# A change to a kernel

A Trainium2 kernel in raw Bass. Each change is traced through the code before it is run; then its result is given, and at the end why.

## The inputs

The reference program's inputs, by name, type and shape:

~~~text
x: float32 [4, 1024, 256]
ctx_1024: float32 [4, 154, 256]
g_xattn: float32 [1]
g_ffn: float32 [1]
L0_xattn_w_sim: float32 [768]
L0_xattn_b_sim: float32 [1]
L0_xattn_W_qv: float32 [1024, 256]
L0_xattn_b_qv: float32 [256]
L0_ffn_w_gate: float32 [768, 256]
L0_ffn_w_up: float32 [768, 256]
L0_ffn_w_down: float32 [256, 768]
~~~

## The kernel

This version passes the check below. Parts that the changes do not touch are left out, as marked.

~~~python
from contextlib import ExitStack
import concourse.bass as bass
from concourse import mybir
from concourse.alu_op_type import AluOpType as ALU
F32 = mybir.dt.float32
F32R = mybir.dt.float32r
F16 = mybir.dt.float16
BF16 = mybir.dt.bfloat16
I16 = mybir.dt.int16
U16 = mybir.dt.uint16
I32 = mybir.dt.int32
ACT = mybir.ActivationFunctionType
AX = mybir.AxisListType
# ... lines 14 to 16 left out
B, S, D = 4, 1024, 256
J = 154
JP = J // 2
FF = 768
KD = D // P
KF = FF // P
TOK = B * S
TB = S // P
# ... lines 25 to 27 left out
NU = 2 * KF
CH = 512
NC = TOK // CH
CD = 256
# ... lines 32 to 41 left out
def build(nc, x, ctx, g_xattn, g_ffn, w_sim, b_sim, w_qv, b_qv, w_gate, w_up, w_down, out):
# ... lines 43 to 71 left out
    def col(n=1):
        used[0] += n
        assert used[0] <= COLS
        return cols[:, used[0] - n:used[0]]
    hid = place(copy_of(r_hid), "hid", [P, KF, TOK], F32)
# ... lines 77 to 95 left out
    oq = place(copy_of(r_tmp), "oq", [P, 2, KF, CD], I16)
    a = copy_of(r_x)
    oh = place(a, "oh", [P, 2, KF, CD], F16)
    ol = place(a, "ol", [P, 2, KF, CD], F16)
    xo = place([r_wg[0], r_wu[1]], "xo", [P, SLOTS, CD // P, D], F32)
    a = copy_of(r_sgn)
    yT = place(a, "yT", [P, KD, TOK], F32)
    xqi = place(a, "xqi", [P, 2, KD, CH], I16)
# ... lines 104 to 106 left out
    xa = place(a, "xa", [P, B * TB, D], F32)
# ... lines 108 to 129 left out
    yb = place(a, "yb", [P, 2, 2, D], F32)
# ... lines 131 to 133 left out
    wdiag = place(a, "wdiag", [P, P], F32)
    ones = place(a, "ones", [P, P], F32)
    st = place(a, "st", [P, 2, 6], F32)
    mv = col(4 * TB).rearrange("p (b t s) -> p b t s", b=2, s=2)
# ... lines 138 to 144 stand in the diff
    gmx, umx, pmx, omx = col(NU + 3), col(NU), col(NU), col(NU + 1)
    c_m1, c_ngm, c_es, c_rs, c_hc = col(), col(), col(), col(), col(KD)
    c_t2 = col(2)
    c_tx, c_tf = c_t2[:, 0:1], c_t2[:, 1:2]
    c_g3, c_pid = col(3), col()
    c_bs = c_g3[:, 2:3]
    c_sm, c_sa, c_pw, c_wt, c_dn = col(), col(), col(), col(), col(3)
    c_loc, c_all = col(5), col(5)
    c_sx, c_ix, c_kg, c_kgq, c_ku, c_kuq = (col() for _ in range(6))
    c_sg, c_rg, c_cg, c_kp, c_kpq = (col() for _ in range(5))
    c_su, c_ru, c_cu, c_sp, c_rp, c_cp = (col() for _ in range(6))
    c_ko, c_koq, c_so, c_ro, c_co, c_ft, c_fin = (col() for _ in range(7))
    ps = [nc.alloc_psum_tensor(f"ps{i}", [P, 4, 512], F32) for i in range(2)]
# ... lines 158 to 166 left out
    with ExitStack() as stack:
        def sem(name):
            return stack.enter_context(nc.semaphore(name))
        x0_in = [sem(f"x0_in{i}") for i in range(NP)]
        xr_in = [sem(f"xr_in{i}") for i in range(1, B)]
        cx_in = [sem(f"cx_in{i}") for i in range(B)]
        small_in, wsim_in, wqv_in = sem("small_in"), sem("wsim_in"), sem("wqv_in")
        wffn_in = [sem(f"wffn_in{i}") for i in range(3)]
        x1_out = sem("x1_out")
        xo_in = [sem(f"xo_in{i}") for i in range(SLOTS)]
        out_out = [sem(f"out_out{i}") for i in range(SLOTS)]
        iota_rdy, pid_ps, pid_rdy, ident_rdy, mhalf_rdy, ones_rdy, rows_ps, tanh_rdy, bs_rdy, w2b_rdy = map(
            sem, ("iota_rdy", "pid_ps", "pid_rdy", "ident_rdy", "mhalf_rdy", "ones_rdy", "rows_ps", "tanh_rdy", "bs_rdy", "w2b_rdy"))
        wcol_ps, wcol_rdy, txb_rdy = map(sem, ("wcol_ps", "wcol_rdy", "txb_rdy"))
        bn_done, mv_done, vp_done, rstd_rdy, nmr_rdy, hv_rdy, ha_norm_rdy, xb_rdy = map(
            sem, ("bn_done", "mv_done", "vp_done", "rstd_rdy", "nmr_rdy", "hv_rdy", "ha_norm_rdy", "xb_rdy"))
        cxT_ps, cxT_rdy, cbi_ps, cbi_rdy, cp_rdy = map(
            sem, ("cxT_ps", "cxT_rdy", "cbi_ps", "cbi_rdy", "cp_rdy"))
        hT_ps, hT_rdy, sc_ps, nm_rdy, exp_rdy, ri_rdy, a_rdy = map(
            sem, ("hT_ps", "hT_rdy", "sc_ps", "nm_rdy", "exp_rdy", "ri_rdy", "a_rdy"))
        at_ps, aT_rdy, hq_ps, hqT_rdy, pr_rdy = map(sem, ("at_ps", "aT_rdy", "hq_ps", "hqT_rdy", "pr_rdy"))
        m1_rdy, diag_rdy, m_ps, ngm_rdy, eb_rdy, ha_rdy, hp_rdy, hsum_rdy, hs_rdy, hc_ps, crs_rdy, hc_rdy, we_rdy = map(
            sem, ("m1_rdy", "diag_rdy", "m_ps", "ngm_rdy", "eb_rdy", "ha_rdy", "hp_rdy", "hsum_rdy", "hs_rdy", "hc_ps", "crs_rdy",
# ... lines 190 to 201 stand in the diff
        half_free = [sem("half0_free"), sem("half1_free")]
        gbank_ps, ubank0_ps, ubank_ps, aubank_rdy = map(sem, ("gbank_ps", "ubank0_ps", "ubank_ps", "aubank_rdy"))
        gqv_rdy, gqa_rdy, gqp_rdy, sqv_rdy, sqp_rdy = map(sem, ("gqv_rdy", "gqa_rdy", "gqp_rdy", "sqv_rdy", "sqp_rdy"))
        ag_rdy, sig_rdy, p_rdy, pq_rdy, au_rdy, o_rdy = map(
            sem, ("ag_rdy", "sig_rdy", "p_rdy", "pq_rdy", "au_rdy", "o_rdy"))
        oq0_rdy, oqs0_rdy, oh0_rdy, dnl_ps, finl_rdy, outl_out = map(
            sem, ("oq0_rdy", "oqs0_rdy", "oh0_rdy", "dnl_ps", "finl_rdy", "outl_out"))
        oqa_rdy, sgn_rdy, oqs_rdy, oh_rdy, os_rdy, dn_ps, fin_rdy = map(
            sem, ("oqa_rdy", "sgn_rdy", "oqs_rdy", "oh_rdy", "os_rdy", "dn_ps", "fin_rdy"))
        passed = sem("passed")
# ... lines 212 to 216 left out
        def bank_of(q):
            return slice(q * CH, (q + 1) * CH)
        def ps_half(hf):
            return ps[hf][:].rearrange("p a n -> p (a n)")
        LAG = 7
        N = B * NP
# ... lines 223 to 229 stand in the diff
        TURNS = [(0, 0), (0, 1), (0, 2), (1, 0), (1, 1), (1, 2), (2, 0), (2, 1), (2, 2)]
        TURN_AT = {19: (0, 1, 2), 20: (3, 4, 5), 21: (6, 7, 8)}
        L = N - 1
        w_banks = [hT_bank, s_bank, a_bank]
# ... lines 234 to 243 left out
        def down_ps(par):
            return ps[0][:, par * (CD // P):(par + 1) * (CD // P), 0:D]
        def ge(eng, s, n):
            if not isinstance(n, int) or n > 0:
                eng.wait_ge(s, n)
# ... lines 249 to 256 left out
        def _(sp):
            for s in range(NP):
                sp.dma_start(xa[:, 2 * s:2 * s + 2, :], x_v[:, 2 * s:2 * s + 2, :]).then_inc(x0_in[s], 16)
# ... lines 260 to 263 left out
            for b in range(1, B):
                sp.dma_start(xa[:, b * TB:(b + 1) * TB, :], x_v[:, b * TB:(b + 1) * TB, :]).then_inc(xr_in[b - 1], 16)
            for b in range(2, B):
# ... lines 267 to 272 left out
            for b in range(B):
                sp.wait_ge(x1_rdy, b * NP + NP)
                sp.dma_start(x1_v[:, b * TB:(b + 1) * TB, :], xa[:, b * TB:(b + 1) * TB, :]).then_inc(x1_out, 16)
            sp.wait_ge(x1_out, 16 * B)
# ... lines 277 to 299 left out
        def _(pool):
            pool.memset(mhalf, -0.5).then_inc(mhalf_rdy, 1)
            def row_std(n):
                pool.wait_ge(vp_done, n + 1)
                q = slice((2 * n) % (2 * TB), (2 * n) % (2 * TB) + 2)
# ... lines 305 to 312 stand in the diff
            def weight_q(m, i):
                if i == 0:
                    pool.wait_ge(wri_rdy, m + 1)
                n = slice(i * NB // 2, (i + 1) * NB // 2)
                wm = wr[:, m, :].rearrange("p (n k) -> p n k", k=QB)[:, n, :]
                pool.tensor_tensor(wm, wm, wri[:, m % 2, n].unsqueeze(2).broadcast_to([P, NB // 2, QB]), ALU.mult).then_inc(wq_rdy, 1)
            def weight_n(m):
                pool.wait_ge(wqf_rdy, m + 1)
                wm = wr[:, m, :].rearrange("p (n k) -> p n k", k=QB)
                pool.tensor_tensor(wm, wm, wsc[:, m % 2].unsqueeze(2).broadcast_to([P, NB, QB]), ALU.mult).then_inc(wn_rdy, 1)
            def row_weigh(b):
                par = b % 2
                pool.wait_ge(eb_rdy, b + 1)
                for t in range(TB // 2, TB):
                    i_ = pool.tensor_scalar(h[:, par, t, :], h[:, par, t, :], eb[:, t:t + 1], 1.0, ALU.mult, ALU.mult)
                i_.then_inc(hp_rdy, 1)
            def row_pair(b):
                par = b % 2
                pool.wait_ge(hp_rdy, b + 1)
                pool.tensor_tensor(h[:, par, 4:6, :], h[:, par, 4:6, :], h[:, par, 6:8, :], ALU.add).then_inc(hsum_rdy, 1)
# ... lines 333 to 340 left out
            def bias_x(n):
                wait_h(pool, n)
                if n == 0:
                    pool.wait_ge(txb_rdy, 1)
                x_ = xa[:, 2 * n:2 * n + 2, :]
                pool.tensor_tensor(x_, x_, txb[:].unsqueeze(1).broadcast_to([P, 2, D]), ALU.add).then_inc(xb_rdy, 1)
            pool.wait_ge(mhalf_rdy, 1)
            for n in range(NP):
                row_std(n)
            for m in range(N + LAG):
                b, s = m // NP, m % NP
# ... lines 352 to 380 stand in the diff
                pool.wait_ge(loc_rdy, n)
                pool.partition_all_reduce(c_all[:, n:n + 1], c_loc[:, n:n + 1], P, RMAX).then_inc(all_rdy, 1)
            def gate_int(u):
                pool.tensor_scalar(half_of(gq, u), half_of(hid, u), c_cg, 1.0, ALU.mult, ALU.mult).then_inc(gqp_rdy, 1)
            def sigmoid_int(u):
                pool.wait_ge(sig_rdy, u + 1)
                pool.wait_ge(p_rdy, u)
                pool.tensor_scalar(sq[0][:], half_of(hid, u), 65536.0, 1.0, ALU.mult, ALU.mult).then_inc(sqp_rdy, 1)
            over_all(1)
            pool.wait_ge(scales, 2)
# ... lines 391 to 399 left out
        def _(pe):
            def turn_context(b):
                pe.wait_ge(cx_in[b], 16)
                ge(pe, ngm_rdy, b - 1)
                ge(pe, hc_rdy, b - 2)
                ge(pe, cbi_rdy, b)
# ... lines 406 to 410 left out
            def context_bias(b):
                pe.wait_ge(cxT_rdy, b + 1)
                ge(pe, hc_rdy, b - 1)
# ... lines 414 to 416 left out
            def turn_h(n):
                b, s, par = place_of(n)
                wait_h(pe, n)
                ge(pe, hT_rdy, n)
# ... lines 421 to 425 left out
            def score(n):
# ... lines 427 to 429 left out
                ge(pe, nm_rdy, n)
                if n in W_AT:
                    pe.wait_ge(wall_rdy, W_AT.index(n) + 1)
# ... lines 433 to 455 left out
            def project(n, largest_of=None):
# ... lines 457 to 459 left out
                for t in range(2):
# ... lines 461 to 472 left out
                    if n == L:
                        mm.then_inc(l_f_ps, 1)
# ... lines 475 to 498 left out
            def turn_y(n):
                pe.wait_ge(y_rdy, n + 1)
# ... lines 501 to 505 left out
                tr.then_inc(yT_ps, 1)
            def turn_y_last(t):
                pe.wait_ge(l_y_rdy, t + 1)
                ge(pe, yT_rdy, L)
                for d in range(KD):
                    tr = pe.transpose((y_bank if t == 0 else hq_bank)[:, d * P:(d + 1) * P],
                                      yb[:, L % 2, t, d * P:(d + 1) * P], ident[:])
                tr.then_inc(l_yT_ps, 1)
            def keep_warm(n):
                for i in range(n):
                    pe.matmul(f_bank[0], wgh[:, 0, 0:P], wgl[:, 0, 0:CH], start=True, stop=True)
            def batch_max(b):
                pe.wait_ge(diag_rdy, b + 1)
                pe.wait_ge(cbi_rdy, min(b + 2, B))
                pe.matmul(m_bank[:, 0:P], ones[:], diag[:], start=True, stop=True).then_inc(m_ps, 1)
            def batch_cols(b):
                pe.wait_ge(hs_rdy, b + 1)
                pe.wait_ge(cxT_rdy, min(b + 3, B))
                for d in range(KD):
                    pe.matmul(m_bank[:, HC + d:HC + d + 1], h[:, b % 2, 0, d * P:(d + 1) * P], ones[:, 0:1], start=True, stop=True)
                pe.matmul(m_bank[:, HC + KD:HC + KD + 1], ones[:], c_es, start=True, stop=True).then_inc(hc_ps, 1)
            def weight_max(m):
                pe.wait_ge(wdiag_rdy, m + 1)
                pe.wait_ge(nm_rdy, min(W_AT[m], N))
# ... lines 530 to 558 left out
            pe.wait_ge(w2b_rdy, KD)
            context_bias(0)
            for m in range(N + LAG):
                b, s = m // NP, m % NP
# ... lines 563 to 572 stand in the diff
                    project_first(b - 1)
                if m < N:
                    turn_h(m)
                if s == 3 and b + 1 < B:
                    turn_context(b + 1)
                if 1 <= m < N:
# ... lines 579 to 586 stand in the diff
                    attend(m - 3)
                if LAG < m:
                    turn_y(m - LAG - 1)
                if s == 3 and b + 1 < B:
                    context_bias(b + 1)
                if LAG <= m and late:
                    project_rest(b - 1)
                if m in W_AT:
                    weight_max(W_AT.index(m))
                for i in TURN_AT.get(m, ()):
                    turn_w(i)
            pe.wait_ge(x1_rdy, L)
# ... lines 599 to 604 left out
            pe.wait_ge(hc_rdy, B)
            pe.matmul(m_bank[:, 0:P], ones[:], diag[:], start=True, stop=True).then_inc(ym_ps, 1)
            keep_warm(10)
            def hidden_unit(k, hf, wh, wl, done, first, bank_ps=None):
                pe.wait_ge(half_free[hf], k + 1 + done)
                for q in range(4):
                    c = 4 * hf + q
                    n = slice(c * CH, (c + 1) * CH)
# ... lines 613 to 636 left out
            def down(c, par):
                pe.wait_ge(oh_rdy, c + 1)
                ge(pe, fin_rdy, c - 1)
# ... lines 640 to 689 left out
        def _(act):
# ... lines 691 to 697 left out
            def norm_x(n):
                b, s, par = place_of(n)
                act.wait_ge(nmr_rdy, n - NF + 1)
                ge(act, hc_ps, b - 1)
                for t in range(2 * s, 2 * s + 2):
                    c = par * TB + t
                    a_ = act.activation(h[:, par, t, :], xa[:, b * TB + t, :], ACT.Identity,
                                        bias=nmr[:, c:c + 1], scale=rstd[:, c:c + 1])
                a_.then_inc(ha_norm_rdy, 1)
            def turned_h(n):
                b, s, par = place_of(n)
                act.wait_ge(hT_ps, n + 1)
                ge(act, f_ps, n - 2 * NP + 1)
                act.activation(hT[:, par, :, s * PT:(s + 1) * PT], hT_bank.rearrange("p (d n) -> p d n", d=KD),
                               ACT.Copy).then_inc(hT_rdy, 1)
            def exps(n):
                b, s, par = place_of(n)
                act.wait_ge(nm_rdy, n + 1)
                for t in range(2):
                    c = par * TB + 2 * s + t
                    a_ = act.activation(sc[:, n % 3, t, :], sc[:, n % 3, t, :], ACT.Exp, bias=nm[:, c:c + 1], scale=-1.0,
                                        accum_out=rs[:, c:c + 1])
                a_.then_inc(exp_rdy, 1)
            def normed(n):
                b, s, par = place_of(n)
                act.wait_ge(ri_rdy, n + 1)
                for t in range(2):
                    c = par * TB + 2 * s + t
                    a_ = act.activation(sc[:, n % 3, t, :], sc[:, n % 3, t, :], ACT.Copy, scale=ri[:, c:c + 1])
                a_.then_inc(a_rdy, 1)
            def turned_a(n):
                b, s, par = place_of(n)
                act.wait_ge(at_ps, n + 1)
                ge(act, hq_ps, n - 2)
                act.activation(aT[0:JP, n % 3, :, :],
                               a_bank[0:JP, :].rearrange("p (k n) -> p k n", k=2), ACT.Copy).then_inc(aT_rdy, 1)
            def attended(n):
                b, s, par = place_of(n)
                act.wait_ge(hq_ps, n + 1)
# ... lines 737 to 747 stand in the diff
                    y_ = act.activation(yT[:, :, at:at + P], (y_bank if t == 0 else hq_bank)[:, 0:D].rearrange("p (d n) -> p d n", d=KD),
                                        ACT.Copy)
                y_.then_inc(yT_rdy, 1)
            def turned_context(b):
                act.wait_ge(cxT_ps, b + 1)
                ge(act, cbi_ps, b)
                act.activation(cxT[:], m_bank[:, 0:2 * J].rearrange("p (d j) -> p d j", d=KD), ACT.Copy).then_inc(cxT_rdy, 1)
            def context_k(b):
                act.wait_ge(cxT_rdy, b + 1)
                ge(act, sc_ps, NP * (b - 1))
                for d in range(KD):
                    a_ = act.activation(cp[:, b % 2, d, :], cxT[:, d, :], ACT.Identity, bias=wcol[:, d:d + 1],
                                        scale=wcol[:, 2 * KD + d:2 * KD + d + 1])
                a_.then_inc(cp_rdy, 1)
            def batch_exp(b):
                c = (b % 2) * TB
                act.wait_ge(ngm_rdy, b + 1)
                ge(act, hc_ps, b)
                act.activation(eb, nm[:, c:c + TB], ACT.Exp, bias=c_ngm, scale=-1.0, accum_out=c_es).then_inc(eb_rdy, 1)
            def row_weigh(b):
                act.wait_ge(eb_rdy, b + 1)
                for t in range(TB // 2):
                    a_ = act.activation(h[:, b % 2, t, :], h[:, b % 2, t, :], ACT.Copy, scale=eb[:, t:t + 1])
                a_.then_inc(ha_rdy, 1)
            def weight_f(m):
                act.wait_ge(wqi_rdy, m + 1)
                act.activation(wr[:, m, :], wqi[:], ACT.Copy).then_inc(wqf_rdy, 1)
            def turned_w(i):
                m, q = TURNS[i]
                act.wait_ge(wt_ps, i + 1)
                act.activation(w_part(m, q, 0), w_seen(m, q), ACT.Copy).then_inc(wth_rdy, 1)
            turned_context(0)
            act.wait_ge(wcol_rdy, 1)
# ... lines 781 to 799 stand in the diff
                if 3 <= m <= N + 2:
                    attended(m - 3)
                if 1 <= m <= N:
# ... lines 803 to 809 stand in the diff
                if s == 3 and b + 1 < B:
                    context_k(b + 1)
                if m in VALUES_AT:
                    weight_f(VALUES_AT.index(m))
                for i in TURN_AT.get(m, ()):
# ... lines 815 to 822 stand in the diff
            act.wait_ge(x1_out, 16 * B)
            with act.Fori(0, KF - 1) as k:
                for hf in range(2):
                    act.wait_ge(unit_ps, k * 2 + hf + 1)
                    act.activation(unit(hid, k, hf), ps_half(hf), ACT.Copy).then_inc(half_free[hf], 1)
            act.preload_act_table(ACT.Sigmoid)
            act.wait_ge(gm_done, NU - 1)
            act.activation(half_of(hid, NU - 2), ps_half(0), ACT.Copy).then_inc(half_free[0], 1)
            for q in range(4):
                act.wait_ge(gm_done, NU + q)
                a_ = act.activation(half_of(hid, NU - 1)[:, bank_of(q)], ps[1][:, q, :], ACT.Copy)
            a_.then_inc(half_free[1], 1)
            act.wait_ge(scales, 2)
            def gate_int(u):
                act.activation(half_of(gq, u), half_of(hid, u), ACT.Copy, scale=c_cg).then_inc(gqa_rdy, 1)
            def gate_sigmoid(u):
# ... lines 839 to 845 left out
                act.activation(half_of(hid, u), half_of(gq, u), ACT.Sigmoid, scale=c_sg).then_inc(sig_rdy, 1)
            def gate_abs(u):
                ge(act, p_rdy, u - 1)
                act.activation(ag[:, u % 2, :], half_of(gq, u), ACT.Abs).then_inc(ag_rdy, 1)
            act.activation(ag[:, 0, :], half_of(hid, 0), ACT.Abs, scale=c_cg).then_inc(ag_rdy, 1)
# ... lines 851 to 856 left out
            def first_up(u):
                act.wait_ge(scales, 3)
                act.wait_ge(unit_ps, 2 * NU + u + 1)
                act.wait_ge(p_rdy, NU - 1 + u)
                act.activation(au[:, u, :], ps_half(u), ACT.Abs, scale=c_cu).then_inc(au_rdy, 1)
            def product_int(k, hf):
                ge(act, o_rdy, k * 2 + hf - 1)
                act.activation(pq[hf][:], unit(hid, k, hf), ACT.Copy, scale=c_cp).then_inc(pq_rdy, 1)
            def up_int(k, hf):
                act.wait_ge(unit_ps, 2 * NU + k * 2 + hf + 1)
                plain(act)
                act.activation(au[:, hf, :], ps_half(hf), ACT.Abs, scale=c_cu).then_inc(au_rdy, 1)
            first_up(0)
            act.wait_ge(scales, 4)
            act.activation(pq[0][:], half_of(hid, 0), ACT.Copy, scale=c_cp).then_inc(pq_rdy, 1)
            first_up(1)
            act.activation(pq[1][:], half_of(hid, 1), ACT.Copy, scale=c_cp).then_inc(pq_rdy, 1)
# ... lines 874 to 878 left out
            for q in range(4):
                act.wait_ge(ubank0_ps if q < 3 else unit_ps, q + 1 if q < 3 else 3 * NU - 1)
                a_ = act.activation(au[:, 0, bank_of(q)], ps[0][:, q, :], ACT.Abs, scale=c_cu)
            a_.then_inc(au_rdy, 1)
            product_int(KF - 1, 1)
            for q in range(4):
                act.wait_ge(ubank_ps if q < 3 else unit_ps, q + 1 if q < 3 else 3 * NU)
                act.activation(au[:, 1, bank_of(q)], ps[1][:, q, :], ACT.Abs,
                               scale=c_cu).then_inc(aubank_rdy if q < 3 else au_rdy, 1)
            def gate_sign(c):
                sg = gq[:, :, ds(c * CD, CD)].bitcast(BF16)
                act.activation(sg, sg, ACT.Sign).then_inc(sgn_rdy, 1)
            act.wait_ge(half_free[0], 3 * KF + 1)
            gate_sign(0)
            gate_sign(1)
            act.wait_ge(scales, 5)
# ... lines 895 to 901 stand in the diff
                product_q(i, i % 2)
                gate_sign(i + 1)
            with act.Fori(1, ND // SLOTS - 1) as g:
# ... lines 905 to 912 left out
        def _(dve):
            done = [0]
            def link(ins):
                done[0] += 1
                ins.then_inc(chain, 1)
                dve.wait_ge(chain, done[0])
            def stats(n):
                b, s, par = place_of(n)
                for t in range(2 * s, 2 * s + 2):
                    dve.bn_stats(st[:, t % 2, :], xa[:, b * TB + t, :]).then_inc(bn_done, 1)
# ... lines 923 to 929 left out
            def norm_x(n):
                b, s, par = place_of(n)
                dve.wait_ge(rstd_rdy, n + 1)
                for t in range(2 * s, 2 * s + 2):
                    c = par * TB + t
                    i_ = dve.tensor_scalar(h[:, par, t, :], xa[:, b * TB + t, :], mv[:, par, t, 0:1], rstd[:, c:c + 1],
                                           ALU.subtract, ALU.mult)
                i_.then_inc(hv_rdy, 1)
# ... lines 938 to 945 left out
            def scored(n):
# ... lines 947 to 950 left out
                ge(dve, at_ps, n - 2)
                for t in range(2):
                    c = par * TB + 2 * s + t
                    i_ = dve.tensor_tensor_reduce(sc[:, n % 3, t, :], s_bank[:, t * J:(t + 1) * J], cbi[:, par, :], -1.0,
                                                  3.4e38, ALU.add, ALU.min, nm[:, c:c + 1])
                i_.then_inc(nm_rdy, 1)
            def normed(n):
                b, s, par = place_of(n)
                c = par * TB + 2 * s
                dve.wait_ge(exp_rdy, n + 1)
                dve.reciprocal(ri[:, c:c + 2], rs[:, c:c + 2]).then_inc(ri_rdy, 1)
            def attended(n):
# ... lines 963 to 966 left out
                ge(dve, f_ps, n - 2 * NP + 1)
                dve.tensor_tensor(prT[:, par, :, q], hqT[:, par, :, q], hT[:, par, :, q], ALU.mult).then_inc(pr_rdy, 1)
            def residual(n):
# ... lines 970 to 972 left out
                x_ = xa[:, g:g + 2, :]
# ... lines 974 to 976 left out
                for t in range(2):
                    i_ = dve.bn_stats(st[:, t, :], xa[:, g + t, :])
                i_.then_inc(bn2_done, 1)
                dve.wait_ge(bn2_done, n + 1)
                for t in range(2):
# ... lines 982 to 996 stand in the diff
                    dve.wait_ge(l_f_ps, t + 1)
                    i_ = dve.scalar_tensor_tensor(x_, last_f(t), c_tx, x_, ALU.mult, ALU.add)
                    i_.then_inc(l_x1_rdy if t == 0 else x1_rdy, 1)
                    dve.wait_ge(l_x1_rdy if t == 0 else x1_rdy, 1 if t == 0 else N)
                    dve.bn_stats(st[:, t, :], x_).then_inc(l_bn_done, 1)
                    dve.wait_ge(l_bn_done, t + 1)
# ... lines 1003 to 1023 stand in the diff
                                  apply_absolute_value=True).then_inc(ym_done, 1)
            def batch_max(b):
                c = (b % 2) * TB
                dve.wait_ge(nm_rdy, b * NP + NP)
                dve.tensor_reduce(c_m1, nm[:, c:c + TB], AX.X, ALU.min).then_inc(m1_rdy, 1)
                dve.wait_ge(m1_rdy, b + 1)
                dve.tensor_scalar(diag[:], ident[:], c_m1, None, ALU.mult).then_inc(diag_rdy, 1)
            def batch_shift(b):
                dve.wait_ge(m_ps, b + 1)
                dve.tensor_reduce(c_ngm, m_bank[:, 0:P], AX.X, ALU.min).then_inc(ngm_rdy, 1)
            def summary(b):
                dve.wait_ge(hc_ps, b + 1)
                dve.reciprocal(c_rs, m_bank[:, HC + KD:HC + KD + 1]).then_inc(crs_rdy, 1)
                dve.wait_ge(crs_rdy, b + 1)
                dve.tensor_scalar(c_hc, m_bank[:, HC:HC + KD], c_rs, None, ALU.mult).then_inc(hc_rdy, 1)
                dve.wait_ge(hc_rdy, b + 1)
                ge(dve, f_ps, NP * (b - 1))
                if b == 0:
                    dve.wait_ge(wqv_in, 16)
                for d in range(KD):
                    i_ = dve.scalar_tensor_tensor(we[:, b % 2, d, :], wv[:, 3 * KD + d, :], c_hc[:, d:d + 1], wv[:, d, :],
                                                  ALU.mult, ALU.add)
                i_.then_inc(we_rdy, 1)
# ... lines 1047 to 1050 left out
            def ulink(i, ins):
                ins.then_inc(uchain, 1)
                dve.wait_ge(uchain, i + 1)
            def weight_scales(m):
                dve.wait_ge(wffn_in[m], 16)
                ge(dve, wn_rdy, m - 1)
                ws, wi = wsc[:, m % 2], wri[:, m % 2]
                wlink(WS * m, dve.tensor_reduce(ws, wr[:, m, :].rearrange("p (n k) -> p n k", k=QB),
                                              AX.X, ALU.max, apply_absolute_value=True))
                wlink(WS * m + 1, dve.tensor_scalar(ws, ws, 1.0 / 7.0, EPS, ALU.mult, ALU.max))
                wlink(WS * m + 2, dve.tensor_reduce(c_sm, ws, AX.X, ALU.max))
                ge(dve, wm_ps, m)
                dve.tensor_scalar(wdiag[:], ident[:], c_sm, None, ALU.mult).then_inc(wdiag_rdy, 1)
                dve.reciprocal(wi, ws).then_inc(wri_rdy, 1)
            def weight_unit(m):
                dve.wait_ge(wm_ps, m + 1)
                dve.tensor_reduce(c_sa, s_bank[:, 3 * P:4 * P], AX.X, ALU.max).then_inc(wall_rdy, 1)
# ... lines 1068 to 1075 left out
            def weight_part(i):
                m, q = TURNS[i]
                dve.wait_ge(wth_rdy, i + 1)
                dve.tensor_tensor(w_part(m, q, 1), w_seen(m, q), w_part(m, q, 0), ALU.subtract).then_inc(wt_rdy, 1)
# ... lines 1080 to 1107 left out
            stats(3)
            norm_x(2)
            dve.wait_ge(tanh_rdy, 1)
            dve.tensor_scalar(txb[:], f_bank[1][:, 0:D], c_tx, None, ALU.mult).then_inc(txb_rdy, 1)
# ... lines 1112 to 1127 stand in the diff
                    norm_x(m + 1)
                if NF <= m + 1 < N:
                    row_shift(m + 1)
                if s == 0 and 1 <= b < B:
# ... lines 1132 to 1146 stand in the diff
                    stats(m + 3)
                if 1 <= m < N:
# ... lines 1149 to 1164 stand in the diff
                if LAG <= m and late:
                    residual(m - LAG)
                for i in TURN_AT.get(m, ()):
                    if i < 8:
                        weight_part(i)
            last_y()
            def largest(n, counts, m):
                dve.wait_ge(*counts)
                dve.tensor_reduce(c_loc[:, n:n + 1], m, AX.X, ALU.max).then_inc(loc_rdy, 1)
            def overall(n):
                dve.wait_ge(all_rdy, n)
                return c_all[:, n:n + 1]
# ... lines 1177 to 1188 stand in the diff
                    dve.tensor_scalar(c_ku, c_sx, c_dn[:, 1:2], None, ALU.mult).then_inc(half_free[1], 1)
                n = slice(c * CH, (c + 1) * CH)
                if c == 0:
                    for d in range(KD):
                        dve.wait_ge(xqi0_rdy if d == 0 else xqi_rdy, 1)
                        dve.tensor_copy(xh[:, d, n], xqi[:, 0, d]).then_inc(xh0_rdy if d == 0 else xh_rdy, 1)
                    dve.wait_ge(xh0_rdy, 1)
                else:
                    dve.wait_ge(xqi_rdy, c + 1)
                    dve.tensor_copy(xh[:, :, n], xqi[:, c % 2]).then_inc(xh_rdy, 1)
                dve.wait_ge(xh_rdy, c + 1)
                dve.tensor_tensor(xl[:, :, n], xqi[:, c % 2], xh[:, :, n], ALU.subtract).then_inc(xq_rdy, 1)
# ... lines 1201 to 1204 left out
            link(dve.tensor_scalar(c_ft, c_tf, c_dn[:, 2:3], None, ALU.mult))
            with dve.Fori(0, KF - 1) as k:
                for hf in range(2):
                    dve.wait_ge(half_free[hf], k + 2)
                    dve.tensor_reduce(gmx[:, ds(k * 2 + hf, 1)], unit(hid, k, hf), AX.X, ALU.max,
                                      apply_absolute_value=True).then_inc(gm_done, 1)
            dve.wait_ge(unit_ps, NU - 1)
            dve.tensor_reduce(gmx[:, NU - 2:NU - 1], ps_half(0), AX.X, ALU.max, apply_absolute_value=True).then_inc(gm_done, 1)
            for q in range(4):
                dve.wait_ge(gbank_ps if q < 3 else unit_ps, q + 1 if q < 3 else NU)
                dve.tensor_reduce(gmx[:, NU - 1 + q:NU + q], ps[1][:, q, :], AX.X, ALU.max,
                                  apply_absolute_value=True).then_inc(gm_done, 1)
            largest(1, (gm_done, NU + 3), gmx)
            v = overall(1)
            link(dve.tensor_scalar(c_sg, v, c_kgq, EPS, ALU.mult, ALU.max))
            link(dve.reciprocal(c_rg, c_sg))
            dve.tensor_scalar(c_cg, c_rg, c_kg, None, ALU.mult).then_inc(scales, 1)
            dve.wait_ge(scales, 2)
            dve.wait_ge(half_free[0], 2)
            dve.tensor_scalar(half_of(gq, 0), half_of(hid, 0), c_cg, None, ALU.mult).then_inc(gqv_rdy, 1)
            link(dve.tensor_scalar(c_kp, c_sg, 1.0 / 65536.0, None, ALU.mult))
            link(dve.tensor_scalar(c_kpq, c_kp, 1.0 / QMAX, None, ALU.mult))
            def up_max(u):
                dve.wait_ge(unit_ps, NU + u + 1)
                dve.tensor_reduce(umx[:, u:u + 1], ps_half(u % 2), AX.X, ALU.max,
                                  apply_absolute_value=True).then_inc(half_free[u % 2], 1)
            def sigmoid_int(u):
                dve.wait_ge(sig_rdy, u + 1)
                ge(dve, p_rdy, u - 1)
                dve.tensor_scalar(sq[u % 2][:], half_of(hid, u), 65536.0, None, ALU.mult).then_inc(sqv_rdy, 1)
            def gated_max(u):
# ... lines 1236 to 1240 left out
                dve.tensor_tensor_reduce(half_of(hid, u), ag[:, u % 2, :], sq[u % 2][:], 1.0, 0.0,
                                         ALU.mult, ALU.max, pmx[:, u:u + 1]).then_inc(p_rdy, 1)
            for u in range(NU):
# ... lines 1244 to 1249 left out
                if u == NU - 1:
# ... lines 1251 to 1253 left out
                    dve.tensor_scalar(c_cu, c_ru, c_ku, None, ALU.mult).then_inc(scales, 1)
# ... lines 1255 to 1267 left out
            def last_product_max(part):
# ... lines 1269 to 1273 left out
                dve.tensor_tensor_reduce(half_of(hid, NU - 1)[:, n], pq[1][:, n], au[:, 1, n], 1.0, 0.0,
                                         ALU.mult, ALU.max, omx[:, NU - 1 + part:NU + part]).then_inc(o_rdy, 1)
            v = overall(3)
            link(dve.tensor_scalar(c_sp, v, c_kpq, EPS, ALU.mult, ALU.max))
            link(dve.reciprocal(c_rp, c_sp))
            dve.tensor_scalar(c_cp, c_rp, c_kp, None, ALU.mult).then_inc(scales, 1)
            for u in range(NU - 1):
                product_sign(u)
                if u == 0:
                    link(dve.tensor_scalar(c_ko, c_su, c_sp, None, ALU.mult))
                    link(dve.tensor_scalar(c_koq, c_ko, 1.0 / QMAX, None, ALU.mult))
# ... lines 1285 to 1289 left out
            link(dve.tensor_scalar(c_so, v, c_koq, EPS, ALU.mult, ALU.max))
            link(dve.reciprocal(c_ro, c_so))
            dve.tensor_scalar(c_co, c_ro, c_ko, None, ALU.mult).then_inc(scales, 1)
            link(dve.tensor_scalar(c_fin, c_so, c_ft, None, ALU.mult))
# ... lines 1294 to 1300 left out
            def signed(c, par):
                sg = gq[:, :, ds(c * CD, CD)].bitcast(BF16)
                dve.wait_ge(oqa_rdy, c + 1)
                dve.wait_ge(sgn_rdy, c + 1)
                dve.tensor_tensor(oq[:, par], oq[:, par], sg, ALU.mult).then_inc(oqs_rdy, 1)
                dve.wait_ge(oqs_rdy, c + 1)
                ge(dve, dn_ps, c - 1)
                dve.tensor_copy(oh[:, par], oq[:, par]).then_inc(oh_rdy, 1)
                dve.wait_ge(oh_rdy, c + 1)
                dve.tensor_tensor(ol[:, par], oq[:, par], oh[:, par], ALU.subtract).then_inc(os_rdy, 1)
# ... lines 1311 to 1314 left out
                dve.scalar_tensor_tensor(y_, down_ps(i % 2), c_fin, y_, ALU.mult, ALU.add).then_inc(fin_rdy, 1)
            def signed_first():
                sg = gq[:, :, 0:CD].bitcast(BF16)
                dve.wait_ge(sgn_rdy, 1)
# ... lines 1319 to 1327 stand in the diff
                dve.wait_ge(oh_rdy, 1)
                dve.tensor_tensor(ol[:, 0], oq[:, 0], oh[:, 0], ALU.subtract).then_inc(os_rdy, 1)
            def final_last():
                i = SLOTS - 1
                dve.wait_ge(xo_in[i], 16 * (ND // SLOTS))
                for t in range(CD // P):
# ... lines 1334 to 1355 left out
def kernel(**inputs):
# ... lines 1357 to 1365 left out
    out = nc.dram_tensor("out_dram", (B, S, D), F32, kind="ExternalOutput").ap()
# ... lines 1367 to 1369 left out
~~~

## The check

Each version is built for the chip and then run in the instruction-level simulator with its race detector on. The run must end, and the outputs must be finite and agree with the reference within bounds. A version can fail by a data race, a semaphore race, a deadlock, NaN or inf, wrong values, a read of memory that it has not written, or a refusal by the build. The simulator fills memory that was never written with NaN and refuses most reads of bytes that still belong to an earlier tile.

## Change 1, to the kernel above

~~~diff
--- before.py
+++ after.py
@@ -138,7 +138,8 @@
     vp, rstd, nmr = col(2 * TB), col(2 * TB), col(2 * TB)
     mhalf = col(TB)
     mv2 = col(4).rearrange("p (t s) -> p t s", s=2)
-    vp2, rstd2 = col(2), col(2)
+    c_lm = col(2)
+    vp2, rstd2, nm2, nmr2 = col(2), col(2), col(2), col(2)
     nm, rs, ri = col(2 * TB), col(2 * TB), col(2 * TB)
     eb = col(TB)
     ymx = col(B * NP + 1)
@@ -190,12 +191,12 @@
                   "hc_rdy", "we_rdy"))
         f_ps, x1_rdy, bn2_done, mv2_done, vp2_done, rstd2_rdy, y_rdy, ym_done, yT_ps, yT_rdy = map(
             sem, ("f_ps", "x1_rdy", "bn2_done", "mv2_done", "vp2_done", "rstd2_rdy", "y_rdy", "ym_done", "yT_ps", "yT_rdy"))
-        uchain = sem("uchain")
+        uchain, pow2_done = sem("uchain"), sem("pow2_done")
         wchain, wall_rdy, wdiag_rdy, wm_ps, wri_rdy, wq_rdy, wqi_rdy, wqf_rdy, wn_rdy, wt_ps, wth_rdy, wt_rdy = map(
             sem, ("wchain", "wall_rdy", "wdiag_rdy", "wm_ps", "wri_rdy", "wq_rdy", "wqi_rdy", "wqf_rdy", "wn_rdy", "wt_ps", "wth_rdy", "wt_rdy"))
         ydiag_rdy, ym_ps = sem("ydiag_rdy"), sem("ym_ps")
-        l_f_ps, l_x1_rdy, l_bn_done, l_mv_done, l_vp_done, l_rstd_rdy, l_y_rdy, l_yT_ps = map(
-            sem, ("l_f_ps", "l_x1_rdy", "l_bn_done", "l_mv_done", "l_vp_done", "l_rstd_rdy", "l_y_rdy", "l_yT_ps"))
+        l_f_ps, l_xc_rdy, l_x1_rdy, l_bn_done, l_mv_done, l_vp_done, l_rstd_rdy, l_y_rdy, l_yT_ps = map(
+            sem, ("l_f_ps", "l_xc_rdy", "l_x1_rdy", "l_bn_done", "l_mv_done", "l_vp_done", "l_rstd_rdy", "l_y_rdy", "l_yT_ps"))
         loc_rdy, all_rdy, chain, scales = map(sem, ("loc_rdy", "all_rdy", "chain", "scales"))
         xqi0_rdy, xqi_rdy, xh0_rdy, xh_rdy, xq_rdy, unit_ps, gm_done = map(
             sem, ("xqi0_rdy", "xqi_rdy", "xh0_rdy", "xh_rdy", "xq_rdy", "unit_ps", "gm_done"))
@@ -223,7 +224,7 @@
         W_AT = [10, 14, 17]
         SCALES_AT = [9, 13, 15]
         VALUES_AT = [12, 16, 18]
-        NORMS_AT = [12, 18, 19]
+        NORMS_AT = [12, 18, 20]
         NF = 2 * NP
         WARM = 24
         HC = P + D
@@ -305,8 +306,12 @@
                 pool.tensor_tensor(rstd[:, q], vp[:, q], mhalf[:, 0:2], ALU.pow).then_inc(rstd_rdy, 1)
             def y_std(n):
                 pool.wait_ge(vp2_done, n + 1)
-                pool.tensor_tensor(rstd2, vp2, mhalf[:, 0:2], ALU.pow).then_inc(rstd2_rdy, 1)
+                ge(pool, y_rdy, n)
+                pool.tensor_tensor(rstd2, vp2, mhalf[:, 0:2], ALU.pow).then_inc(pow2_done, 1)
+                pool.wait_ge(pow2_done, n + 1)
+                pool.tensor_tensor(nmr2, nm2, rstd2, ALU.mult).then_inc(rstd2_rdy, 1)
             def y_std_last():
+                pool.wait_ge(y_rdy, L)
                 for t in range(2):
                     pool.wait_ge(l_vp_done, t + 1)
                     pool.tensor_tensor(rstd2[:, t:t + 1], vp2[:, t:t + 1], mhalf[:, 0:1], ALU.pow).then_inc(l_rstd_rdy, 1)
@@ -352,29 +357,27 @@
                 if s == 3 and 4 <= m < N + 4:
                     for n in range(2):
                         bias_x(m - 5 + n)
-                if s == 1 and 1 <= b <= B:
-                    row_weigh(b - 1)
-                if m == N:
+                if s == 0 and 4 <= m < N + 4:
                     for n in range(2):
                         bias_x(m - 4 + n)
+                if s == 1 and 1 <= b < B or m == N:
+                    row_weigh(b - 1)
+                    row_pair(b - 1)
                 if m == N + 1:
-                    row_pair(b - 1)
                     row_add(b - 1)
+                for i in range(3):
+                    if m == NORMS_AT[i] and i > 0:
+                        weight_n(i)
                 if LAG <= m < L + LAG:
                     y_std(m - LAG)
-                if s == 1 and 1 <= b < B:
-                    row_pair(b - 1)
                 if s == 2 and 1 <= b < B:
                     row_add(b - 1)
                 if 1 <= m and m + 3 < N:
                     row_std(m + 3)
-                if s == 0 and 4 <= m < N:
-                    for n in range(2):
-                        bias_x(m - 4 + n)
                 for i in range(3):
                     if m in (SCALES_AT[i] + 1, SCALES_AT[i] + 2):
                         weight_q(i, m - SCALES_AT[i] - 1)
-                    if m == NORMS_AT[i]:
+                    if m == NORMS_AT[i] and i == 0:
                         weight_n(i)
             y_std_last()
             def over_all(n):
@@ -563,10 +566,6 @@
                 late = s == 3 and b < B
                 if m == N:
                     score(m - 1)
-                if m == N + 1:
-                    batch_max(b - 1)
-                if m == N + 2:
-                    batch_cols(b - 1)
                 if LAG <= m and not late:
                     project(m - LAG, b - 1 if s == 1 and b < B else None)
                 if LAG <= m and late:
@@ -579,8 +578,10 @@
                     score(m - 1)
                 if 2 <= m <= N + 1:
                     turn_a(m - 2)
-                if s == 1 and b == 1:
+                if s == 1 and b == 1 or m == N:
                     batch_max(b - 1)
+                if m == N + 2:
+                    batch_cols(b - 1)
                 if s == 3 and 1 <= b < B:
                     batch_cols(b - 1)
                 if 3 <= m <= N + 2:
@@ -737,11 +738,23 @@
                 ge(act, f_ps, n - 2 * NP + 1)
                 act.activation(hqT[:, par, :, s * PT:(s + 1) * PT], hq_bank.rearrange("p (d n) -> p d n", d=KD),
                                ACT.Copy).then_inc(hqT_rdy, 1)
+            def norm_y(n):
+                act.wait_ge(rstd2_rdy, n + 1)
+                ge(act, yT_ps, n - 1)
+                for t in range(2):
+                    a_ = act.activation(yb[:, n % 2, t, :], xa[:, 2 * n + t, :], ACT.Identity, bias=nmr2[:, t:t + 1], scale=rstd2[:, t:t + 1])
+                a_.then_inc(y_rdy, 1)
             def turned_y(n):
                 act.wait_ge(yT_ps, n + 1)
                 act.activation(yT[:, :, n * PT:(n + 1) * PT], y_bank.rearrange("p (d n) -> p d n", d=KD),
                                ACT.Copy).then_inc(yT_rdy, 1)
+            def norm_y_last(t):
+                act.wait_ge(l_xc_rdy, 2 * t + 2)
+                act.wait_ge(l_rstd_rdy, t + 1)
+                act.activation(yb[:, L % 2, t, :], yb[:, L % 2, t, :], ACT.Copy, scale=rstd2[:, t:t + 1]).then_inc(l_y_rdy, 1)
             def turned_y_last():
+                norm_y_last(0)
+                norm_y_last(1)
                 for t in range(2):
                     act.wait_ge(l_yT_ps, t + 1)
                     at = L * PT + t * P
@@ -781,19 +794,23 @@
             context_k(0)
             for m in range(N + LAG):
                 b, s = m // NP, m % NP
+                if LAG < m:
+                    norm_y(m - LAG - 1)
                 if m < N:
                     turned_h(m)
                 if s == 3 and b + 1 < B:
                     turned_context(b + 1)
-                if s == 1 and 1 < b <= B:
+                if s == 1 and 1 < b < B:
                     batch_exp(b - 1)
-                if m == N + 1:
-                    row_weigh(b - 1)
+                if m == N:
+                    exps(m - 1)
                 if NF <= m + 1 < N and s < 3:
                     norm_x(m + 1)
                 if 2 <= m <= N + 1:
                     turned_a(m - 2)
-                if 1 <= m <= N:
+                if m == N:
+                    batch_exp(b - 1)
+                if 1 <= m < N:
                     exps(m - 1)
                 if NF <= m + 1 < N and s == 3:
                     norm_x(m + 1)
@@ -803,7 +820,7 @@
                     normed(m - 1)
                 if s == 1 and b == 1:
                     batch_exp(b - 1)
-                if s == 1 and 1 <= b < B:
+                if s == 1 and 1 <= b < B or m == N:
                     row_weigh(b - 1)
                 if LAG < m:
                     turned_y(m - LAG - 1)
@@ -815,8 +832,7 @@
                     turned_w(i)
             turned_y_last()
             act.wait_ge(scales, 1)
-            for d in range(KD):
-                act.activation(xqi[:, 0, d], yT[:, d, 0:CH], ACT.Copy, scale=c_ix).then_inc(xqi0_rdy if d == 0 else xqi_rdy, 1)
+            act.activation(xqi[:, 0, 1], yT[:, 1, 0:CH], ACT.Copy, scale=c_ix).then_inc(xqi_rdy, 1)
             for c in range(1, NC):
                 ge(act, xq_rdy, c - 1)
                 act.activation(xqi[:, c % 2], yT[:, :, c * CH:(c + 1) * CH], ACT.Copy, scale=c_ix).then_inc(xqi_rdy, 1)
@@ -895,7 +911,7 @@
             def product_q(c, par):
                 ge(act, os_rdy, c - 1)
                 act.activation(oq[:, par], hid[:, :, ds(c * CD, CD)], ACT.Copy, scale=c_co).then_inc(oqa_rdy, 1)
-            for g in range(3):
+            for g in range(1, 3):
                 k = slice(2 * g, 2 * g + 2)
                 act.activation(oq[:, 0, k], hid[:, k, 0:CD], ACT.Copy, scale=c_co).then_inc(oq0_rdy if g < 2 else oqa_rdy, 1)
             for i in range(1, SLOTS):
@@ -982,15 +998,11 @@
                     i_ = dve.bn_aggr(mv2[:, t, :], st[:, t, :])
                 i_.then_inc(mv2_done, 1)
                 dve.wait_ge(mv2_done, n + 1)
+                ge(dve, rstd2_rdy, n)
+                dve.tensor_scalar(nm2, mv2[:, :, 0], -1.0, None, ALU.mult)
                 dve.tensor_scalar(vp2, mv2[:, :, 1], LN_EPS, None, ALU.add).then_inc(vp2_done, 1)
-            def norm_x1(n):
-                dve.wait_ge(rstd2_rdy, n + 1)
-                ge(dve, yT_ps, n - 1)
-                for t in range(2):
-                    i_ = dve.tensor_scalar(yb[:, n % 2, t, :], xa[:, 2 * n + t, :],
-                                           mv2[:, t, 0:1], rstd2[:, t:t + 1], ALU.subtract, ALU.mult)
-                i_.then_inc(y_rdy, 1)
             def last_y():
+                max_y(L - 1)
                 dve.wait_ge(xb_rdy, N)
                 def last_stats(t):
                     x_ = xa[:, 2 * L + t, :]
@@ -1003,21 +1015,20 @@
                     dve.bn_aggr(mv2[:, t, :], st[:, t, :]).then_inc(l_mv_done, 1)
                     dve.wait_ge(l_mv_done, t + 1)
                     dve.tensor_scalar(vp2[:, t:t + 1], mv2[:, t, 1:2], LN_EPS, None, ALU.add).then_inc(l_vp_done, 1)
-                def last_norm(t):
-                    dve.wait_ge(l_rstd_rdy, t + 1)
+                def last_centred(t):
                     if t == 0:
                         dve.wait_ge(yT_ps, L - 1)
-                    dve.tensor_scalar(yb[:, L % 2, t, :], xa[:, 2 * L + t, :], mv2[:, t, 0:1], rstd2[:, t:t + 1],
-                                      ALU.subtract, ALU.mult).then_inc(l_y_rdy, 1)
-                def last_max(t):
-                    dve.wait_ge(l_y_rdy, t + 1)
-                    return dve.tensor_reduce(ymx[:, L + t:L + t + 1], yb[:, L % 2, t, :], AX.X, ALU.max, apply_absolute_value=True)
+                    dve.tensor_scalar(yb[:, L % 2, t, :], xa[:, 2 * L + t, :], mv2[:, t, 0:1], None, ALU.subtract).then_inc(l_xc_rdy, 1)
+                    dve.wait_ge(l_xc_rdy, 2 * t + 1)
+                    dve.tensor_reduce(c_lm[:, t:t + 1], yb[:, L % 2, t, :], AX.X, ALU.max,
+                                      apply_absolute_value=True).then_inc(l_xc_rdy, 1)
                 last_stats(0)
+                last_centred(0)
                 last_stats(1)
-                last_norm(0)
-                last_max(0)
-                last_norm(1)
-                last_max(1).then_inc(ym_done, 1)
+                last_centred(1)
+                dve.wait_ge(l_xc_rdy, 4)
+                dve.wait_ge(l_rstd_rdy, 2)
+                dve.tensor_tensor(ymx[:, L:L + 2], c_lm, rstd2, ALU.mult).then_inc(ym_done, 1)
             def max_y(n):
                 dve.wait_ge(y_rdy, n + 1)
                 dve.tensor_reduce(ymx[:, n:n + 1], yb[:, n % 2].rearrange("p t d -> p (t d)"), AX.X, ALU.max,
@@ -1112,16 +1123,13 @@
             for m in range(N + LAG - 1):
                 b, s = m // NP, m % NP
                 late = s == 3 and b < B
-                if m == N + 1:
-                    batch_shift(b - 1)
+                if m == N + 2:
+                    summary(b - 1)
                 if 4 <= m <= N + 3:
                     attended(m - 4)
                 if m == N:
                     scored(m - 1)
                     batch_max(b - 1)
-                    normed(m - 1)
-                if m == N + 2:
-                    summary(b - 1)
                 if m == 0:
                     norm_x(3)
                 if 3 <= m and m + 1 < NF:
@@ -1132,15 +1140,19 @@
                     context_bias(b)
                 if s == 1 and 1 < b < B:
                     batch_shift(b - 1)
-                if s == 0 and LAG < m <= N:
-                    norm_x1(m - LAG - 1)
+                if LAG < m:
                     max_y(m - LAG - 1)
+                if m == N:
+                    normed(m - 1)
+                    batch_shift(b - 1)
                 if LAG <= m and not late:
                     residual(m - LAG)
                 if 1 <= m < N:
                     scored(m - 1)
                 if s == 0 and 1 <= b < B:
                     batch_max(b - 1)
+                if s == 3 and 2 <= b < B:
+                    summary(b - 1)
                 if 1 <= m and m + 3 < N:
                     if s == 1:
                         dve.wait_ge(xr_in[b], 16)
@@ -1149,16 +1161,12 @@
                     normed(m - 1)
                 if s == 1 and b == 1:
                     batch_shift(b - 1)
-                if LAG <= m and not late:
-                    norm_x1(m - LAG)
-                if s == 3 and 1 <= b < B:
+                if s == 3 and b == 1:
                     summary(b - 1)
-                if LAG <= m and not late:
-                    max_y(m - LAG)
                 for i in range(3):
                     if m == SCALES_AT[i]:
                         weight_scales(i)
-                    if m == W_AT[i]:
+                    if m == W_AT[i] + (i == 2):
                         weight_unit(i)
                     if m == VALUES_AT[i]:
                         weight_values(i)
@@ -1177,12 +1185,14 @@
             dve.wait_ge(ym_done, N)
             link(dve.tensor_reduce(c_loc[:, 0:1], ymx, AX.X, ALU.max))
             dve.tensor_scalar(diag[:], ident[:], c_loc[:, 0:1], None, ALU.mult).then_inc(ydiag_rdy, 1)
+            weight_part(8)
             dve.wait_ge(ym_ps, 1)
             link(dve.tensor_reduce(c_all[:, 0:1], m_bank[:, 0:P], AX.X, ALU.max))
             link(dve.tensor_scalar(c_sx, c_all[:, 0:1], 1.0 / QMAX, EPS, ALU.mult, ALU.max))
             dve.reciprocal(c_ix, c_sx).then_inc(scales, 1)
-            weight_part(8)
+            dve.wait_ge(scales, 1)
             dve.wait_ge(yT_rdy, N)
+            dve.tensor_scalar(xqi[:, 0, 0], yT[:, 0, 0:CH], c_ix, None, ALU.mult).then_inc(xqi0_rdy, 1)
             dve.tensor_scalar(c_kg, c_sx, c_dn[:, 0:1], None, ALU.mult).then_inc(half_free[0], 1)
             for c in range(NC):
                 if c == NC // 2:
@@ -1319,9 +1329,13 @@
                 for g in range(3):
                     k = slice(2 * g, 2 * g + 2)
                     n = g + 1 if g < 2 else 1
-                    dve.wait_ge(oq0_rdy if g < 2 else oqa_rdy, n)
                     done_ = oqs0_rdy if g < 2 else oqs_rdy
-                    dve.tensor_tensor(oq[:, 0, k], oq[:, 0, k], sg[:, k], ALU.mult).then_inc(done_, 1)
+                    if g == 0:
+                        dve.wait_ge(scales, 5)
+                        dve.scalar_tensor_tensor(oq[:, 0, k], hid[:, k, 0:CD], c_co, sg[:, k], ALU.mult, ALU.mult).then_inc(done_, 1)
+                    else:
+                        dve.wait_ge(oq0_rdy if g < 2 else oqa_rdy, 1)
+                        dve.tensor_tensor(oq[:, 0, k], oq[:, 0, k], sg[:, k], ALU.mult).then_inc(done_, 1)
                     dve.wait_ge(done_, n)
                     dve.tensor_copy(oh[:, 0, k], oq[:, 0, k]).then_inc(oh0_rdy if g < 2 else oh_rdy, 1)
                 dve.wait_ge(oh0_rdy, 2)
~~~

### Trace

1. The hunks, in order.
- Columns: adds `c_lm`, `nm2`, `nmr2`, six more of `cols`.
- Semaphores: adds `pow2_done`, `l_xc_rdy`.
- `NORMS_AT[2]` goes from 19 to 20.
- Pool `y_std`: waits `y_rdy`, writes `rstd2` and then `nmr2`; `y_std_last` waits `y_rdy >= L`.
- Pool loop: `bias_x`, `row_weigh`, `row_pair`, `weight_n` moved; the last batch moves to m = N.
- PE loop: `batch_max(3)` moves to m = N, `batch_cols(3)` later inside m = N + 2.
- ACT: new `norm_y` (reads `xa`, `nmr2`, `rstd2`, writes `yb`) and `norm_y_last`.
- ACT loop: `norm_y` first; `exps(15)`, `batch_exp(3)`, `row_weigh(3)` at m = N.
- ACT: `xqi[:, 0, 0]` and `oq[:, 0, 0:2]` leave for DVE.
- DVE `residual` writes `nm2`; `norm_x1` removed; `last_y` gains `max_y(L - 1)`, `last_centred`, `c_lm`.
- DVE loop: `max_y` one trip later, `summary`, `batch_shift`, `normed` moved, `weight_unit(2)` at m = 18.
- DVE tail: `weight_part(8)` earlier, new `xqi` write, fused first `oq` piece.

2. Constants. TB = 8 and x0 loads take two tiles each, so NP = 4, N = 16, L = 15, LAG = 7, NF = 8. The PE, Pool and ACT loops run m = 0..22; the DVE loop is `range(N + LAG - 1)`, m = 0..21. `COLS` is left out, so the column total cannot be compared with it.

3. Counts of `y_rdy`. ACT issues `norm_y(m - 8)` for m = 8..22, n = 0..14, so `y_rdy` ends at 15. Pool `y_std(m - 7)` runs for m = 7..21, n = 0..14, and `rstd2_rdy` ends at 15, matching `act.wait_ge(rstd2_rdy, n + 1)`. DVE `residual(m - 7)` runs for m = 7..21, n = 0..14. `y_std_last` waits for 15, which is reached.

4. Counts of `max_y` and `ym_done`. In the loop `if LAG < m: max_y(m - LAG - 1)` covers m = 8..21, n = 0..13; `last_y` adds n = 14 and the final product adds one: 16 = N, as `dve.wait_ge(ym_done, N)` asks. `ymx` has 17 columns: 0..14 from `max_y`, 15 and 16 from `ymx[:, L:L + 2]`. All are written.

5. `nm2` and `vp2`. Can residual(n) overwrite them under Pool's reads of trip n - 1? `ge(dve, rstd2_rdy, n)` stands before both writes, and `rstd2_rdy` = n comes from the `nmr2` product of trip n - 1, which itself follows `pow2_done`. The `nm2` write has no increment of its own; the next DVE instruction raises `vp2_done`, the pattern the passing code uses for grouped writes, and the Trainium skill (PSUM — Partial Sum Buffer) states the VectorE queue is strict FIFO.

6. `mv2`. residual(n + 1) writes it by `bn_aggr` while residual(n) read it. Between them DVE runs `max_y(n)`, waiting `y_rdy >= n + 1`, which descends from `rstd2_rdy` n + 1 and `vp2_done` n + 1. For late trips `max_y(m - 8)` still precedes the residual at the end of the trip, and `last_y` begins with `max_y(14)`. The chain holds.

7. `rstd2`, `nmr2`. `ge(pool, y_rdy, n)` holds the pow of trip n until `norm_y(n - 1)` has read both. `y_std_last` is held by `y_rdy >= 15`. `norm_y`'s read of `xa[:, 2n + t]` follows the residual write through `bn2_done`, `mv2_done`, `vp2_done`, `rstd2_rdy`.

8. `yb[:, n % 2]`. `norm_y(n)` overwrites the slot read by `turn_y(n - 2)` and `max_y(n - 2)`. The PE read: `ge(act, yT_ps, n - 1)`. Is the DVE read closed now that the writer is ACT? `max_y(n - 2)` is issued at m = n + 6, residual(n) at m = n + 7, later on DVE, and its `vp2_done` leads to `rstd2_rdy` n + 1. DVE never waits on `ym_done` there, so this order rests on a later same-engine increment. For the last tile, `last_centred(0)` writes slot 1 after `yT_ps >= 14` (`turn_y(13)`); `norm_y(13)` is covered by `y_rdy`.

9. Last tile. `l_xc_rdy` goes 1 (subtract 0), 2 (reduce 0), 3, 4. DVE waits 1 and 3; ACT waits 2 and 4 before scaling in place, so each scaling follows the reduce. Subtract 1 is issued after `last_stats(1)`; increments come from one engine only. `c_lm * rstd2` equals the maximum of the scaled row, as rstd is positive. `turn_y_last(0)` waits `yT_rdy >= 15`; ACT raises it by `turned_y(14)` at m = 22, before `norm_y_last`. No cycle there.

10. Cycle test on a middle trip, m = 12. ACT `norm_y(4)` needs Pool `y_std(4)` (m = 11) and DVE residual(4), late, at the end of m = 11. DVE's m = 11 work needs `exps(10)` from ACT m = 11 and PE `project_rest` at m = 11, all earlier. DVE `max_y(4)` waits on ACT's first instruction of m = 12. Pool at m = 11 issues `bias_x(6)`, `bias_x(7)` before `y_std(4)`; at m = 12 `bias_x(8)`, `bias_x(9)` come first, waiting for h rows normed by ACT at m = 7, 8. `bias_x` order 0,1 (m = 4), 2,3 (m = 7), up to 14,15 (m = 19) stays ascending.

11. m = 16. PE `score(15)`, `project(9)`, `turn_a(14)`, `batch_max(3)`. DVE `scored(15)`, `batch_max(3)`, `max_y(8)`, `normed(15)`, `batch_shift(3)`. ACT `norm_y(8)`, `exps(15)`, `turned_a(14)`, `batch_exp(3)`. `turn_a(14)` needs `normed(14)` of m = 15. Pool `row_weigh(3)` waits `eb_rdy` 4, and `norm_y(8)` needs `y_std(8)` of m = 15 and `turn_y(6)` of m = 14. `batch_max(3)` on PE waits `cbi_rdy` 4 and writes `m_bank[:, 0:P]`; `summary(2)` read the same tensor at DVE m = 15, ahead of the DVE `batch_max(3)` that raises `diag_rdy`. `batch_exp(3)` waits `hc_ps >= 3`, raised at m = 15. `row_weigh(3)` rescales `h[:, 1]`; `bias_x` waits only on counts, and `turn_h(15)` precedes `score(15)`.

12. m = 18. DVE `summary(3)` comes first and waits `hc_ps` 4. PE issues `project(11)`, then `batch_cols(3)`. `project(11)` follows residual(10) of m = 17 at most; its waits are left out. `row_add(3)` is at Pool m = 17. DVE runs `weight_unit(2)` before `weight_values(2)`; `s_bank` is next used by `turn_w` at m = 19, whose waits are left out.

13. Weights. ACT `weight_f(2)` at m = 18, Pool `weight_n(2)` at m = 20 ahead of `y_std(13)`, turns of matrix 2 at m = 21. `weight_n(1)` at m = 18 needs `weight_f(1)` of m = 16. `weight_part(8)` waits `turned_w(8)` of ACT m = 21, already issued.

14. Tail. The DVE `xqi[:, 0, 0]` write follows `scales >= 1` and `yT_rdy >= 16`; the later copy waits `xqi0_rdy`. ACT keeps `xqi_rdy` at 8 in all. `oq0_rdy` now ends at 1 and g = 1 waits for 1. The fused g = 0 piece waits `scales >= 5` and `sgn_rdy`; `c_co` descends from the `o_rdy` maxima, so `hid` is final. Multiplying by the sign before the int16 conversion gives the same value if the conversion is symmetric; the Trainium skill does not say how either engine rounds. DVE already writes int16 from fp32 (`half_of(gq, 0)`).

15. Weighing. No certain fault appears in the printed lines: counts agree, no cycle was found. The riskiest new access is ACT's write of `yb[:, n % 2]` against `max_y(n - 2)`, closed by `act.wait_ge(rstd2_rdy, n + 1)` through `vp2_done`; next is the `nm2` write signalled by its neighbour, then PSUM bank sharing at m = 16 and 18 in unprinted lines. The forecast is a pass, with a data race the main remaining risk.

Verdict before the run: it passes the check (chance of passing: 62 in 100).

### Result

The version passed the check. It also gave the right result on a Trainium2 chip.

## Why change 1 passed

A near version failed with a data race:

~~~text
RaceCondition: Single-core race (core 0)
WRITE(yb_94) without proper synchronization with prior op READ(yb_94) which is DVE instruction #415, but this WRITE is only synchronized with DVE instructions through #414.
Prior Instruction I-3768 : DVE TensorReduce wait:S[l_xc_rdy]>=1 out=[dt.float32@cols_50_set+92:[[320, 128], [1, 1]]] in=[dt.float32@yb_94_set+512:[[1024, 128], [1, 256]]] op=AluOpType.max axis=AxisListType.X apply_absolute_value=True 
[cut]
~~~

From that version to this one:

~~~diff
--- before.py
+++ after.py
@@ -750,5 +750,5 @@
                                ACT.Copy).then_inc(yT_rdy, 1)
             def norm_y_last(t):
-                act.wait_ge(l_xc_rdy, t + 1)
+                act.wait_ge(l_xc_rdy, 2 * t + 2)
                 act.wait_ge(l_rstd_rdy, t + 1)
                 act.activation(yb[:, L % 2, t, :], yb[:, L % 2, t, :], ACT.Copy, scale=rstd2[:, t:t + 1]).then_inc(l_y_rdy, 1)
@@ -1020,10 +1020,12 @@
                         dve.wait_ge(yT_ps, L - 1)
                     dve.tensor_scalar(yb[:, L % 2, t, :], xa[:, 2 * L + t, :], mv2[:, t, 0:1], None, ALU.subtract).then_inc(l_xc_rdy, 1)
-                    dve.wait_ge(l_xc_rdy, t + 1)
-                    return dve.tensor_reduce(c_lm[:, t:t + 1], yb[:, L % 2, t, :], AX.X, ALU.max, apply_absolute_value=True)
+                    dve.wait_ge(l_xc_rdy, 2 * t + 1)
+                    dve.tensor_reduce(c_lm[:, t:t + 1], yb[:, L % 2, t, :], AX.X, ALU.max,
+                                      apply_absolute_value=True).then_inc(l_xc_rdy, 1)
                 last_stats(0)
                 last_centred(0)
                 last_stats(1)
-                link(last_centred(1))
+                last_centred(1)
+                dve.wait_ge(l_xc_rdy, 4)
                 dve.wait_ge(l_rstd_rdy, 2)
                 dve.tensor_tensor(ymx[:, L:L + 2], c_lm, rstd2, ALU.mult).then_inc(ym_done, 1)
~~~

The tightest place is the last tile. There `yb[:, L % 2, t, :]` is written by DVE's subtract, read by DVE's reduce into `c_lm`, and then scaled in place by ACT in `norm_y_last`. The deciding rule, which the message bears out: a write has to be ordered after the earlier reader, for instance by a wait on a count raised by that reader or by a later compute instruction of its engine.

In the near version only the subtract raised `l_xc_rdy`. For t = 0, `act.wait_ge(l_xc_rdy, t + 1)` was met at 1, before the reduce. The other wait, `l_rstd_rdy`, descends from the `vp2` write of `last_stats(0)`, which is earlier still. The message names the reduce, I-3768 with `wait:S[l_xc_rdy]>=1`, as DVE instruction #415, and says the write was synchronized only through #414, likely the subtract. The writer's line is cut; it is likely the ACT Copy.

Here the reduce also increments, so the counts run 1, 2, 3, 4, and `act.wait_ge(l_xc_rdy, 2 * t + 2)` asks for 2 and 4, each raised by the reduce of that t. `dve.wait_ge(l_xc_rdy, 4)` takes the place of `link` ahead of the read of `c_lm`. The kernel before the change needed none of this: `last_norm` wrote `yb` once and `last_max` read it after `l_y_rdy`. On a chip the near version could put partly scaled values into `c_lm` (not run).

The trace in hindsight. Step 9 decided it: counts 1 to 4 on `l_xc_rdy`, with ACT waiting for 2 and 4. Step 15 ranked another access, `norm_y` against `max_y(n - 2)`, as riskiest.

Step 14, "keeps `xqi_rdy` at 8 in all", recounts right: 1 + 7. 

The pass settles the doubts of steps 5 and 8, signalling through a later DVE increment, and the int16 rounding of step 14 stayed within bounds. Steps 2, 10, 12 and 13 rested on left-out lines: `COLS`, `wait_h`, the waits of `project` and `turn_w`; step 12's "follows residual(10) of m = 17 at most" was a guess.

To carry over. When part of a computation moves to another engine that rewrites a buffer in place, list every earlier reader of that buffer as well as its writer. Check that the count the new engine waits for is raised by the last reader, or descends from a later compute increment on that reader's engine, recounting the semaphore for each trip.
